# A change to a kernel

A Trainium2 kernel in Tile. Each change is traced through the code before it is run; then its result is given, and at the end why.

## The inputs

From the reference program:

~~~python
kernel_name = 'mk_gnn_resnorm_d1_gnn_160_9e9229'
def setup_inputs(seed: int = 0):
    np.random.seed(seed)
    _w = jnp.asarray
    def _rec_inputs():
        import jax
        import jax.numpy as jnp
        _gk = jax.random.key(seed)
        x = -1.686e-05 + 1 * jax.random.normal(jax.random.fold_in(_gk, 1), (50000, 160), jnp.float32)
        _s = jax.random.randint(jax.random.fold_in(_gk, 2), (800000,), 0, 50000, jnp.int32)
        _d = jax.random.randint(jax.random.fold_in(_gk, 3), (800000,), 0, 50000, jnp.int32)
        _loop = jnp.arange(50000, dtype=jnp.int32)
        src = jnp.concatenate([_s, _d, _loop])
        dst = jnp.concatenate([_d, _s, _loop])
        _o = jnp.argsort(dst, stable=True)
        src = src[_o]
        dst = dst[_o]
        edge_attr_4 = (-0.000107899 + 1.00008 * jax.random.normal(jax.random.fold_in(_gk, 11), (1650000, 4), jnp.float32))
        return x, src, dst, edge_attr_4
    x, src, dst, edge_attr_4 = _rec_inputs()
    def _L0_gnn_setup():
        import jax, jax.numpy as jnp
        import numpy as np
        N, E = (50000, 800000)
        MUL0, MUL1 = (64, 32)
        D = MUL0 + 3 * MUL1
        INV3 = float(1.0 / np.sqrt(3.0))
        INV6 = float(1.0 / np.sqrt(6.0))
        C0 = float(1.0 / np.sqrt(MUL0 + MUL1))
        C1 = float(np.sqrt(3.0 / (MUL0 + 2 * MUL1)))
        LIN_S = float(1.0 / np.sqrt(MUL0))
        LIN_V = float(1.0 / np.sqrt(MUL1))
        key = jax.random.key(seed)
        ks = jax.random.split(key, 10)
        x = jax.random.normal(ks[0], (N, D), dtype=jnp.float32)
        sh = jax.random.normal(ks[1], (E, 4), dtype=jnp.float32)
        edge_index = jax.random.randint(ks[2], (2, E), 0, N, dtype=jnp.int64)
        W1 = jax.random.normal(ks[3], (MUL0, MUL0), dtype=jnp.float32)
        W2 = jax.random.normal(ks[4], (MUL1, MUL0), dtype=jnp.float32)
        W3 = jax.random.normal(ks[5], (MUL0, MUL1), dtype=jnp.float32)
        W4 = jax.random.normal(ks[6], (MUL1, MUL1), dtype=jnp.float32)
        W5 = jax.random.normal(ks[7], (MUL1, MUL1), dtype=jnp.float32)
        Ws = jax.random.normal(ks[8], (MUL0, MUL0), dtype=jnp.float32)
        Wv = jax.random.normal(ks[9], (MUL1, MUL1), dtype=jnp.float32)
        return {'x': x, 'sh': sh, 'W1': W1, 'W2': W2, 'W3': W3, 'W4': W4, 'W5': W5, 'Ws': Ws, 'Wv': Wv, 'edge_index': edge_index}
    _L0_gnn_all = _L0_gnn_setup()
    _L0_gnn_in = {k: v for k, v in _L0_gnn_all.items() if k in ('W1', 'W2', 'W3', 'W4', 'W5', 'Ws', 'Wv', )}
    del _L0_gnn_all
    return {
        "x": x,
        "src": src,
        "dst": dst,
        "edge_attr_4": edge_attr_4,
        "L0_gnn_W1": _L0_gnn_in["W1"],
        "L0_gnn_W2": _L0_gnn_in["W2"],
        "L0_gnn_W3": _L0_gnn_in["W3"],
        "L0_gnn_W4": _L0_gnn_in["W4"],
        "L0_gnn_W5": _L0_gnn_in["W5"],
        "L0_gnn_Ws": _L0_gnn_in["Ws"],
        "L0_gnn_Wv": _L0_gnn_in["Wv"],
    }
~~~

## The kernel

This version passes the check below. Parts that the changes do not touch are left out, as marked.

~~~python
import math
from collections import deque
from contextlib import ExitStack
from functools import partial
import concourse.bass as bass
import concourse.tile as tile
from concourse import mybir
from concourse._compat import with_exitstack
from concourse.bass import ds
from concourse.masks import make_identity
F32 = mybir.dt.float32
I32 = mybir.dt.int32
BF16 = mybir.dt.bfloat16
U8 = mybir.dt.uint8
AF = mybir.ActivationFunctionType
ALU = mybir.AluOpType
AX = mybir.AxisListType
ET = mybir.EngineType
PSUM = bass.MemoryType.PSUM
LANDED = mybir.DependencyInfo(mybir.DependencyClass.Sync, mybir.DependencyReason.DATA)
P = 128
MUL0, MUL1 = 64, 32
D = MUL0 + 3 * MUL1
NK = 4
EPS = 1e-5
HALF = 0.5
# ... lines 27 to 30 left out
LIN_S = 1.0 / math.sqrt(MUL0)
LIN_V = 1.0 / math.sqrt(MUL1)
W = 32
QG = P // W
FB = P // NK
ND = D // FB
PG = 2
SG = 20
HEAD = 100
BP = 2
SB = 4
RP = 128
RS = 16
KM = 31
REST = 70
# ... lines 46 to 49 left out
    nb = n_nodes // nblk
    again = 9
    per_unit = P * n_nodes / n_edges
    group = max(g for g in range(1, 17)
                if g == 1 or (g + 0.2) * per_unit + 1 + 5 * math.sqrt(g * per_unit * per_unit / P) <= W)
# ... lines 55 to 59 left out
    rows = math.ceil((n_edges - eh) / row) + 2
# ... lines 61 to 65 left out
def tile_gnn_resnorm(ctx: ExitStack, tc: tile.TileContext, x, src, dst, attr, W1, W2, W3, W4, W5, Ws, Wv, out, n_edges):
    nc = tc.nc
    N = x.shape[0]
    NBLK, NB, GA, G, NU, NG, L, NH, NR, FAR = plan(N, n_edges)
    EH = NH * G * P
    degree = n_edges / N
    const = ctx.enter_context(tc.tile_pool(name="const", bufs=1))
    dram = ctx.enter_context(tc.tile_pool(name="dram", bufs=1, space=bass.MemoryType.DRAM))
    ident = const.tile([P, P], F32, name="ident")
    make_identity(nc, ident)
    eps_t = const.tile([P, 1], F32, name="eps_t")
    nc.gpsimd.memset(eps_t, EPS * HALF * HALF)
    slots = const.tile([P, P], F32, name="slots")
    nc.gpsimd.iota(slots, pattern=[[1, P]], base=0, channel_multiplier=0, allow_small_or_imprecise_dtypes=True)
    BWh = const.tile([D // 2, 2, NK, D], F32, name="BWh")
    BWk = const.tile([P, ND, D], F32, name="BWk")
    more = const.tile([1, 2], I32, name="more")
    src1 = src.rearrange("(e o) -> e o", o=1)
    xbytes = x.bitcast(U8).rearrange("n f -> (n f)")
    dst1 = dst.rearrange("(e o) -> e o", o=1)
    def weights(wp, psum):
        BS = wp.tile([MUL0, NK, D], F32, name="BS")
        BV = wp.tile([MUL1, 3, NK, D], F32, name="BV")
# ... lines 89 to 91 left out
        for name, w in (("W1", W1), ("W2", W2), ("W3", W3), ("W4", W4), ("W5", W5), ("Ws", Ws), ("Wv", Wv)):
            wsb[name] = wp.tile(list(w.shape), F32, name=name)
            nc.scalar.dma_start(wsb[name], w)
        def product(a, b):
            ra, ca = wsb[a].shape
            cb = wsb[b].shape[1]
            pt = psum.tile([ca, ra], F32, name="pt", tag="misc")
            nc.tensor.transpose(pt, wsb[a], ident[:ra, :ra])
            at = wp.tile([ca, ra], F32, name=f"{a}T")
            nc.vector.tensor_copy(at, pt)
            pp = psum.tile([ra, cb], F32, name="pp", tag="misc")
            nc.tensor.matmul(pp, at, wsb[b], start=True, stop=True)
            return pp
        def vec(rows, i):
            return rows[:, MUL0:D].rearrange("p (w i) -> p w i", i=3)[:, :, i]
        pp = product("W1", "Ws")
        nc.vector.tensor_scalar_mul(BS[:, 0, 0:MUL0], pp, C0 * LIN_S)
# ... lines 109 to 121 left out
        BVd = dram.tile([D, NK * D], F32, name="BVd")
# ... lines 123 to 128 left out
    def norm1(pool, ph, xt, n):
        y = pool.tile([P, D], F32, name="y")
        nc.vector.scalar_tensor_tensor(y[:n], ph, 0.0, xt, op0=ALU.max, op1=ALU.add)
        st = pool.tile([P, 6], F32, name="st")
        nc.vector.bn_stats(st[:n], y[:n])
        mv = pool.tile([P, 2], F32, name="mv")
        nc.vector.bn_aggr(mv[:n], st[:n])
        return y, mv
    def norm2(pool, mv, n):
        rstd = pool.tile([P, 1], F32, name="rstd")
        nc.scalar.activation(rstd[:n], mv[:n, 1:2], AF.Sqrt, bias=eps_t[:n])
        return rstd
    def norm3(o, y, mv, rstd, n):
        nc.vector.reciprocal(rstd[:n], rstd[:n])
        nc.vector.tensor_scalar(o[:n], y[:n], mv[:n, 0:1], rstd[:n], op0=ALU.subtract, op1=ALU.mult)
        return o
    def near(g):
        p = g * G * P
        return p / degree if p <= EH else EH / degree + (p - EH) / (degree - 1)
    nblocks = math.ceil(N / P)
    S = SB * P
    cuts = sorted({0, NH, NG} | {round(i * NG / 10 / SG) * SG for i in range(10)})
    parts = list(zip(cuts, cuts[1:]))
    offs = []
    for g0, g1 in parts:
        t = min((near(g) / N for g in range(g0, g1 + 1)), key=lambda t: abs(t - 0.5))
        offs.append(math.ceil(5 * math.sqrt(n_edges * max(0, t * (1 - t))) / (degree - 1) + 10))
    NSC = math.ceil(NG / SG)
    part_of = [next(i for i, (g0, g1) in enumerate(parts) if g0 <= s * SG < g1) for s in range(NSC)]
    off_of = [offs[i] for i in part_of]
    low = [max(math.floor(near(g)) - off_of[g // SG] - 1, 0) for g in range(NG)]
    low = [min(low[g:g + 2 * SG]) for g in range(NG)]
    high = [min(math.ceil(near(g)) + off_of[g // SG] + 1, N - 1) for g in range(NG)]
    seg_of = [n // S for n in low]
    NSEG = seg_of[-1] + 1
    assert seg_of == sorted(seg_of) and set(seg_of) == set(range(NSEG)) and NSEG * S >= nblocks * P
    TW = max(h - k * S for h, k in zip(high, seg_of)) + W
    first_of = [seg_of.index(k) for k in range(NSEG)]
    last_of = [max(g for g in range(NG) if low[g] < (b + 1) * P) for b in range(nblocks)]
    with tc.tile_pool(name="once", bufs=1) as once, tc.tile_pool(name="raw", bufs=2) as rawp, \
            tc.tile_pool(name="idx", bufs=2) as idxp, tc.tile_pool(name="rows", bufs=4) as rowp, \
            tc.tile_pool(name="ops", bufs=3) as op, tc.tile_pool(name="sums", bufs=3) as sump, \
            tc.tile_pool(name="ring", bufs=2) as ringp, tc.tile_pool(name="node", bufs=3) as np_, \
            tc.tile_pool(name="ahead", bufs=4) as aheadp, tc.tile_pool(name="outs", bufs=3) as outp, \
            tc.tile_pool(name="psC", bufs=1, space=PSUM) as psC, tc.tile_pool(name="psK", bufs=2, space=PSUM) as psK, \
            tc.tile_pool(name="psP", bufs=1, space=PSUM) as psP, tc.tile_pool(name="psA", bufs=3, space=PSUM) as psA, \
            tc.tile_pool(name="psM", bufs=1, space=PSUM) as psM, ExitStack() as later_pools:
        spotp, ownp = (later_pools.enter_context(tc.tile_pool(name=name, bufs=bufs))
                       for name, bufs in (("spot", 3), ("own", 2)))
        extremes = once.tile([P, 2, NSC], F32, name="extremes")
        count_ = once.tile([1, SG], F32, name="count")
        nc.gpsimd.iota(count_, pattern=[[1, SG]], base=0, channel_multiplier=0, allow_small_or_imprecise_dtypes=True)
        dev = once.tile([1, SG], F32, name="dev")
        nc.vector.memset(dev, 0.0)
        bank = psC.tile([P, 4, P], F32, name="bank")
        slotsP = bank[:, 0, :]
        nc.vector.tensor_copy(slotsP, slots)
        shareP, sumP = bank[:, 3, 64:64 + NK], bank[:, 3, 96:96 + BP * P // W]
        dq, loads = nc.sync, nc.scalar
        begun = []
        def load(s):
            q = loads if s else dq
            g0 = s * SG
            n = (min(NG, g0 + SG) - g0) * G
            if g0 >= NH:
                p0 = g0 * G * P - EH
                r6 = rawp.tile([P, P, 2 + NK], F32, name="r6")
                q.dma_start(r6[:n].rearrange("u p c -> u (p c)"),
                             edges[0, p0 * (2 + NK):(p0 + n * P) * (2 + NK)].rearrange("(u q) -> u q", u=n))
                return s, n, None, r6[:n, :, 0], r6[:n, :, 1], r6[:n, :, 2:]
            e = slice(g0 * G * P, (g0 * G + n) * P)
            ri = rawp.tile([P, 2, P], I32, name="ri")
            ra = rawp.tile([P, P, NK], F32, name="ra")
            q.dma_start(ri[:n, 0, :], src1[e].rearrange("(u p) o -> u (p o)", p=P))
            q.dma_start(ri[:n, 1, :], dst1[e].rearrange("(u p) o -> u (p o)", p=P))
            q.dma_start(ra[:n].rearrange("u p k -> u (p k)"), attr[e].rearrange("(u p) k -> u (p k)", p=P))
            return s, n, ri, None, None, ra[:n]
        def cast(loaded):
            s, n, ri, sf, df, af = loaded
            if ri is not None:
                rf = rawp.tile([P, 2, P], F32, name="rf")
                begun.append(nc.scalar.copy(rf[:n], ri[:n]))
                sf, df = rf[:n, 0, :], rf[:n, 1, :]
            return s, n, sf, df, af
        spot_of, spots_of, ring = {}, {}, {}
        def aim(s, ng, baseB):
            gs, off = slice(s * SG, s * SG + ng), off_of[s]
            g0, g1 = parts[part_of[s]]
            each = near(g0 + 1) - near(g0)
            center = idxp.tile([1, SG], I32, name="center")
            nc.vector.tensor_scalar(center, count_, each, near(g0) + (gs.start - g0) * each, op0=ALU.mult, op1=ALU.add)
            to = idxp.tile([1, SG], F32, name="to")
            nc.vector.scalar_tensor_tensor(to[:, :ng], center[:, :ng], float(-off), baseB[0:1, :ng], op0=ALU.add, op1=ALU.max)
            nc.vector.scalar_tensor_tensor(to[:, :ng], center[:, :ng], float(off), to[:, :ng], op0=ALU.add, op1=ALU.min)
            off_ = idxp.tile([1, SG], F32, name="off_")
            nc.vector.tensor_tensor(off_[:, :ng], baseB[0:1, :ng], to[:, :ng], op=ALU.not_equal)
            nc.vector.tensor_tensor(dev[:, :ng], dev[:, :ng], off_[:, :ng], op=ALU.add)
            spot = spotp.tile([1, SG], I32, name="spot")
            for k in sorted(set(seg_of[gs])):
                u = [g - gs.start for g in range(gs.start, gs.stop) if seg_of[g] == k]
                r = slice(u[0], u[-1] + 1)
                nc.vector.tensor_scalar(spot[:, r], to[:, r], float(-k * S), 0.0, op0=ALU.add, op1=ALU.max)
            spots_of[s] = spot
        def find(g):
            if g not in spot_of:
                s, u = g // SG, g % SG
                n = min(SG // 2, NG - g)
                _, v = nc.values_load_multi_w_load_instructions(
                    spots_of[s][0:1, u:u + n], engines=[ET.DVE], min_val=0, max_val=TW - W,
                    skip_runtime_bounds_check_because="held within bounds")
                for i in range(n):
                    k = seg_of[g + i]
                    spot_of[g + i] = nc.s_assert_within(v[i], low[g + i] - k * S, high[g + i] - k * S,
                                                        skip_runtime_bounds_check_because="held within bounds")
            return spot_of.pop(g)
        def place(cast_):
            s, n, sf, df, af = cast_
            ng = n // G
            first = idxp.tile([P, SG], F32, name="first")
            nc.vector.tensor_scalar(first[:n], starts[:n], df[:, 0:1], None, op0=ALU.mult)
            yield 1
            nc.tensor.matmul(bank[:, 3, :ng], ones[:n], first[:n, :ng], start=True, stop=True)
            baseB = idxp.tile([P, SG], F32, name="baseB")
            nc.vector.tensor_scalar(baseB[:, :ng], bank[:, 3, :ng], float(N - 1), None, op0=ALU.min)
            aim(s, ng, baseB)
            yield 1
            pi = bank[:, 1:3, :]
            nc.tensor.transpose(pi[:, 0, :n], sf, ident[:n, :n])
            nc.tensor.transpose(pi[:, 1, :n], df, ident[:n, :n])
            yield 1.5
            pk = psK.tile([P, NK, P], F32, name="pk")
            for k in range(NK):
                begun.append(nc.tensor.transpose(pk[:, k, :n], af[:, :, k], ident[:n, :n]))
                yield 0.75
            si = idxp.tile([P, P], I32, name="si")
            nc.vector.tensor_scalar(si[:, :n], pi[:, 0, :n], 0.0, float(N - 1), op0=ALU.max, op1=ALU.min)
            rel = idxp.tile([P, P], F32, name="rel")
            nc.vector.scalar_tensor_tensor(
                rel[:, :n].rearrange("p (g j) -> p g j", j=G), pi[:, 1, :n].rearrange("p (g j) -> p g j", j=G),
                float(N - 1), baseB[:, :ng].unsqueeze(2).to_broadcast([P, ng, G]),
                op0=ALU.min, op1=ALU.subtract)
            nc.vector.tensor_reduce(extremes[:, 0, s:s + 1], rel[:, :n], axis=AX.X, op=ALU.min)
            begun.append(nc.vector.tensor_reduce(extremes[:, 1, s:s + 1], rel[:, :n], axis=AX.X, op=ALU.max))
            placed[s] = si, rel, pk
        def gather(placed, u, n):
            xg = rowp.tile([P, PG * G, D], F32, name="xg")
            for j in range(n):
                nc.gpsimd.indirect_dma_start(
                    out=xg[:, j, :], out_offset=None, in_=x,
                    in_offset=bass.IndirectOffsetOnAxis(ap=placed[0][:, u + j:u + j + 1], axis=0))
            return [xg[:, j, :] for j in range(n)]
        def spread(placed, u, n):
            si, rel, pk = placed
            hot = op.tile([P, PG * G, W], F32, name="hot")
            nc.vector.tensor_tensor(hot[:, :n], slotsP[:, 0:W].unsqueeze(1).to_broadcast([P, n, W]),
                                    rel[:, u:u + n].unsqueeze(2).to_broadcast([P, n, W]), op=ALU.is_equal)
            ha = op.tile([P, PG * G, NK, W], F32, name="ha")
            nc.vector.tensor_tensor(ha[:, :n], hot[:, :n].unsqueeze(2).to_broadcast([P, n, NK, W]),
                                    pk[:, :, u:u + n].rearrange("p k u -> p u k").unsqueeze(3)
                                    .to_broadcast([P, n, NK, W]), op=ALU.mult)
            return ha
        written = {"misc": [], "ps": []}
        def fresh(kind):
            written[kind].append([])
        def wrote(kind, ins):
            ws = written[kind]
            for old in ws[-4] if kind == "ps" and len(ws) > 3 else []:
                tc.declare_no_dep(ins.ins, old, reason="its reader has waited for it")
            ws[-1].append(ins.ins)
            return ins
        def group_sums(p, rows, ha):
            ps = psA.tile([P, PG, D], F32, name="ps")
            fresh("ps")
            for j, xr in enumerate(rows):
                mm = nc.tensor.matmul(ps[:, j // G, :], ha[:, j].rearrange("p k w -> p (k w)"), xr,
                                      start=j % G == 0, stop=j % G == G - 1)
                if j % G == 0:
                    wrote("ps", mm)
                else:
                    written["ps"][-1].append(mm.ins)
                yield ps
        def turn_sums(p, ps):
            s, g, ng = pairs[p]
            at = sump.tile([P, PG, ND, W], F32, name="sums")
            nc.vector.transpose(at[:, :ng], ps[:, :ng].rearrange("p g (b f) -> p g b f", f=FB))
            for i in range(ng):
                k = seg_of[g + i]
                if k and g + i == first_of[k]:
# ... lines 317 to 320 left out
                here = ring[k][:, :, ds(find(g + i), W)]
                nc.vector.tensor_tensor(here, here, at[:, i], op=ALU.add)
        halves = ((0, L // 2), (L // 2, L))
        C = 2 + NK
        npacks = math.ceil(NR / RP)
        real = math.ceil((n_edges - EH) / L)
        LW = math.ceil(L / W) * W
        def row_start(r):
            lo, hi = (math.floor(r * L * (1 - 1 / degree)) - 2 * FAR - 2, math.ceil(r * L * (1 - 1 / degree)) + 2 * FAR + 2)
            return (max(lo, 0), hi if r else 0), (max(math.floor((EH + r * L) / degree) - FAR - 2, 0),
                                                  math.ceil((EH + r * L) / degree) + FAR + 2)
        edges = dram.tile([1, (row_start(NR - 1)[0][1] + L) * C], F32, name="edges")
        selves = dram.tile([1, (row_start(NR - 1)[1][1] + W) * NK], F32, name="selves")
        edge_bytes = edges.bitcast(U8).rearrange("o f -> (o f)")
        self_bytes = selves.bitcast(U8).rearrange("o f -> (o f)")
        rows_stored = [0]
        def row_table(tmp):
            NT = npacks * RP
            raw = tmp.tile([1, NT], I32, name="raw")
            at = tmp.tile([1, NT], F32, name="at")
            node = tmp.tile([1, NT], F32, name="node")
            nc.vector.memset(raw[:, NR:], 0)
            with nc.allow_non_contiguous_dma(reason="one number of each row"):
                dq.dma_start(raw[:, :NR], dst[EH:EH + NR * L].rearrange("(o r e) -> o r e", o=1, e=L)[:, :, 0])
            nz = math.ceil((row_start(0)[1][1] + W) / P)
            zeros = tmp.tile([P, nz * NK], F32, name="zeros")
            nc.vector.memset(zeros, 0.0)
            dq.dma_start(selves[0, 0:P * nz * NK].rearrange("(p f) -> p f", p=P), zeros)
            nc.gpsimd.iota(at, pattern=[[L, NT]], base=0, channel_multiplier=0, allow_small_or_imprecise_dtypes=True)
            most, least = math.ceil(EH / degree) + FAR, max(math.floor(EH / degree) - FAR, 0)
            nc.vector.tensor_scalar(node, raw, float(N), float(-most), op0=ALU.min, op1=ALU.add)
            nc.vector.scalar_tensor_tensor(node, at, 1 / degree, node, op0=ALU.mult, op1=ALU.min)
            nc.vector.tensor_scalar(node, node, float(most - least), None, op0=ALU.add)
            nc.vector.scalar_tensor_tensor(node, at, 1 / degree, node, op0=ALU.mult, op1=ALU.max)
            nc.vector.tensor_scalar(node, node, float(least), None, op0=ALU.add)
            nc.vector.tensor_copy(spots[:, :NT], node)
            nc.vector.tensor_copy(node, spots[:, :NT])
            nc.vector.scalar_tensor_tensor(at, at, node[:, 0:1], node, op0=ALU.add, op1=ALU.subtract)
            moved = raw.bitcast(F32)
            nc.vector.scalar_tensor_tensor(moved[:, :NR], raw[:, :NR], float(N), node[:, :NR],
                                           op0=ALU.min, op1=ALU.subtract)
            nc.vector.tensor_reduce(strayed[0:1, 0:1], moved[:, :NR], axis=AX.X, op=ALU.min)
            nc.vector.tensor_reduce(strayed[0:1, 1:2], moved[:, :NR], axis=AX.X, op=ALU.max)
            by_round = spots.rearrange("o (c j t i) -> o c j t i", c=npacks, j=RS, t=2)
            for t, (what, width) in enumerate(((at, C), (node, NK))):
                nc.vector.tensor_scalar(by_round[:, :, :, t, :],
                                        what.rearrange("o (c i j) -> o c j i", c=npacks, j=RS), float(4 * width), None,
                                        op0=ALU.mult)
        def pack(c):
# ... lines 370 to 374 left out
            def read():
                T["pri"] = pri = packp.tile([P, 2, L + 1], I32, name="pri")
                T["pra"] = pra = packp.tile([P, LW, NK], F32, name="pra")
                loads.dma_start(pri[:n, 0, :L], src1[e].rearrange("(r e) o -> r (e o)", e=L))
                loads.dma_start(pri[:n, 1, :L], dst1[e].rearrange("(r e) o -> r (e o)", e=L))
                loads.dma_start(pri[:n, 1, L:], dst1[e0 + L:e0 + L + n * L].rearrange("(r e) o -> r (e o)", e=L)[:, 0:1])
                loads.dma_start(pra[:n, :L].rearrange("r e k -> r (e k)"), attr[e].rearrange("(r e) k -> r (e k)", e=L))
            def begin():
                T["prow"] = rows = packp.tile([P, L + 1, C], F32, name="prow")
# ... lines 384 to 386 left out
                T["marks"] = psP.tile([P, 512], F32, name="marks")
                T["cum"] = packp.tile([P, L + 1], F32, name="cum")
                T["hit"] = packp.tile([P, L], F32, name="hit")
                T["mine"] = packp.tile([P, W, NK], F32, name="mine")
# ... lines 391 to 395 left out
            def count(h, a, e):
                rows, m, cum, hit = T["prow"], T["marks"][:n], T["cum"], T["hit"][:, a:e]
                q = slice(0, e - a)
                nc.scalar.copy(m[:, q], T["pri"][:n, 0, a:e])
                nc.vector.tensor_tensor(hit[:n, q], m[:, q], rows[:n, a:e, 1], op=ALU.is_equal)
                nc.vector.tensor_tensor(m[:, q], m[:, q], rows[:n, a + 1:e + 1, 1], op=ALU.not_equal)
                nc.vector.tensor_tensor(m[:, q], m[:, q], hit[:n, q], op=ALU.mult)
                nc.vector.tensor_tensor_scan(cum[:n, a + 1:e + 1], m[:, q], limit[:n].to_broadcast([n, e - a]),
                                             cum[:n, a:a + 1], op0=ALU.add, op1=ALU.min)
            def mark(h, a, e):
                rows, m, cum, far = T["prow"], T["marks"][:n], T["cum"], T["far"]
                q = slice(0, e - a)
                nc.vector.scalar_tensor_tensor(m[:, q], cum[:n, a:e], float(KM), m[:, q], op0=ALU.is_lt, op1=ALU.mult)
                nc.vector.scalar_tensor_tensor(far[:n, a:e], m[:, q], 0.0, cum[:n, a + 1:e + 1],
                                               op0=ALU.is_equal, op1=ALU.mult)
                nc.vector.tensor_tensor(m[:, q], m[:, q], cum[:n, a + 1:e + 1], op=ALU.mult)
            def examine(h, a, e):
                rows, m, wk = T["prow"], T["marks"][:n], T["hit"][:, a:e]
                q = slice(0, e - a)
                col = slice(2 * c + h, 2 * c + h + 1)
                nc.vector.scalar_tensor_tensor(wk[:n, q], rows[:n, a:e, 1], rows[:n, 0, 1:2], m[:, q],
                                               op0=ALU.subtract, op1=ALU.subtract)
                nc.vector.scalar_tensor_tensor(wk[:n, q], wk[:n, q], 1.0, m[:, q], op0=ALU.add, op1=ALU.mult)
                nc.vector.tensor_reduce(packed[:n, 0, col], wk[:n, q], axis=AX.X, op=ALU.min)
                nc.vector.tensor_reduce(packed[:n, 1, col], wk[:n, q], axis=AX.X, op=ALU.max)
            def aim(h, a, e):
                m, to = T["marks"][:n], T["hit"].bitcast(I32)[:n, a:e]
                q = slice(0, e - a)
                nc.vector.tensor_tensor(to, place_[:n, a:e], m[:, q], op=ALU.subtract)
                nc.vector.tensor_scalar(to, to, W - 1, W, op0=ALU.bitwise_and, op1=ALU.bitwise_or)
                nc.vector.scalar_tensor_tensor(to, m[:, q], 0.0, to, op0=ALU.is_gt, op1=ALU.mult)
            for h, (a, e_) in enumerate(halves):
                steps += [partial(f, h, a, e_) for f in (count, mark, examine, aim)]
            def close():
                rows, cum = T["prow"], T["cum"]
                nc.vector.scalar_tensor_tensor(counts[:n, 0, c:c + 1], cum[:n, L:L + 1], rows[:n, 0, 1:2], rows[:n, L, 1:2],
                                               op0=ALU.add, op1=ALU.subtract)
                f = max(0, min(n, real - 1 - r0))
                if f:
                    nc.vector.tensor_copy(counts[:f, 1, c:c + 1], cum[:f, L:L + 1])
            steps.append(close)
            def shift(b, far, what, last):
                d = 1 << b
                less, m = T["less"], T["marks"]
                mi = m[:n].bitcast(I32)
                for a, e in halves:
# ... lines 442 to 453 left out
                    yield
            def moves(far, what, all_):
                bits = KM.bit_length()
                for b in range(bits):
                    yield from shift(b, T[far].bitcast(I32), T[what], b == bits - 1 and not all_)
            def pick(a, e):
                m = T["marks"][:n, 0:e - a]
                nc.vector.tensor_scalar(m, T["hit"].bitcast(I32)[:n, a:e], float(W), None, op0=ALU.is_equal)
                pra = T["pra"][:n, a:e]
                nc.vector.tensor_tensor(pra, pra, m.unsqueeze(2).to_broadcast([n, e - a, NK]), op=ALU.mult)
            def collect():
                nc.vector.tensor_reduce(T["mine"][:n], T["pra"][:n].rearrange("p (m w) k -> p w k m", w=W),
                                        axis=AX.X, op=ALU.add)
            for far, what, all_ in (("hit", "pra", True), ("far", "prow", False)):
                g = moves(far, what, all_)
                steps += [partial(next, g, None)] * (4 * KM.bit_length() - (0 if all_ else 2))
                if all_:
                    steps += [partial(pick, a, e_) for a, e_ in halves] + [collect]
            steps += [None, None]
            steps += [None, None]
            def store(head, j):
                m = len(range(j, n, RS))
                if not m:
                    return
                ni = RP // RS
                i0 = (c * RS + j) * 2 * ni
# ... lines 480 to 483 left out
                for i in range(m):
                    p = j + i * RS
                    (lo, hi), (nlo, nhi) = row_start(r0 + p)
                    v = nc.s_assert_within(spot[i], lo * 4 * C, hi * 4 * C,
                                           skip_runtime_bounds_check_because="held within bounds")
                    put(edge_bytes, v, T["prow"][p:p + 1, :W if head else L, :])
                    if r0 + p < real:
                        v = nc.s_assert_within(spot[ni + i], nlo * 4 * NK, nhi * 4 * NK,
                                               skip_runtime_bounds_check_because="held within bounds")
                        put(self_bytes, v, T["mine"][p:p + 1, :W // 2 if head else W, :])
            def put(mem, at, what):
                size = 4 * what.shape[1] * what.shape[2]
                dq.dma_start(mem[ds(at, size)].rearrange("(o f) -> o f", o=1),
                             what.bitcast(U8).rearrange("p e c -> p (e c)"))
            def stored():
                rows_stored[0] = r0 + n
            for head, j in [(False, j) for j in range(RS)] + [(True, 0)]:
                steps += [partial(store, head, j), None]
            return steps + [stored] + [None] * REST
        def rows_of(b):
            nb = min(P, N - b * P)
            return nb, slice(b * P, b * P + nb)
        def together(b):
            bs = list(range(b // BP * BP, min(nblocks, b // BP * BP + BP)))
            return bs if all(rows_of(i)[0] == P for i in bs) else [b]
        def ahead(bs):
            nb = rows_of(bs[0])[0]
            n0, n1 = rows_of(bs[0])[1].start, rows_of(bs[-1])[1].stop
            xt = aheadp.tile([P, BP, D], F32, name="xt")
            loads.dma_start(xt[:nb, :len(bs)], x[n0:n1, :].rearrange("(h n) d -> n h d", h=len(bs)))
            return [(xt[:, h],) for h in range(len(bs))]
        def begin_segment(k):
            ring[k] = ringp.tile([P, ND, TW], F32, name="ring")
            own = own_blocks(k)
            end = min((own[-1][-1] + 1) * P, nblocks * P) - k * S if own else 0
            nc.vector.memset(ring[k][:, :, end:], 0.0)
        def own_blocks(k):
            if min((k + 1) * S, N) <= row_start(0)[1][0]:
                return []
            return [list(range(b, min(b + BP, nblocks))) for b in range(k * SB, min((k + 1) * SB, nblocks), BP)]
        def ask_own(k, bs, got, part):
            n0, n1 = rows_of(bs[0])[1].start, rows_of(bs[-1])[1].stop
            assert rows_stored[0] == NR or row_start(rows_stored[0])[1][0] >= n1
            n = n1 - n0
            nq = next(q for q in range(math.ceil(n / W), n + 1) if n % q == 0)
            m = n // nq
            assert nq <= BP * P // W
            if part == 0:
                xr = ownp.tile([P, BP * P // W, D], F32, name="xr")
                sa = ownp.tile([P, BP * P // W, NK], F32, name="sa")
# ... lines 534 to 537 left out
            xr, sa, _ = got
            r = slice(part * W, part * W + m)
            loads.dma_start(xr[r, :nq].rearrange("p q d -> p (q d)"), x[n0:n1, :].rearrange("(w q) d -> w (q d)", q=nq))
            shares = selves[0, n0 * NK:n1 * NK].rearrange("(w f) -> w f", w=m)
            if m < W:
                loads.dma_start(sa[r, :nq].rearrange("p q k -> p (q k)"), shares)
            elif part == 0:
                loads.dma_start(sa[:, :nq].rearrange("p q k -> p (q k)"),
                                shares.unsqueeze(0).to_broadcast([NK, W, nq * NK]))
        def set_own(k, bs, got):
            xr, sa, nq = got
            nc.vector.tensor_tensor(sa[:, :nq], sa[:, :nq], shareP.unsqueeze(1).to_broadcast([P, nq, NK]), op=ALU.mult)
            nc.vector.tensor_reduce(sumP[:, :nq], sa[:, :nq], axis=AX.X, op=ALU.add)
            nc.vector.tensor_tensor(xr[:, :nq], xr[:, :nq], sumP[:, :nq].unsqueeze(2).to_broadcast([P, nq, D]), op=ALU.mult)
            c0 = bs[0] * P - k * S
            c1 = (bs[-1] + 1) * P - k * S
            assert c0 + nq * W <= TW
            nc.vector.transpose(ring[k][:, :, c0:c0 + nq * W].rearrange("p b (w q) -> p q b w", q=nq),
                                xr[:, :nq].rearrange("p q (b f) -> p q b f", f=FB))
            if c0 + nq * W < c1:
                nc.vector.memset(ring[k][:, :, c0 + nq * W:c1], 0.0)
        def block(b, xt, ph):
            nb, row = rows_of(b)
            k, c0 = b // SB, b % SB * P
            for i in range(ND):
                wrote("misc", nc.tensor.matmul(ph[:nb], ring[k][:, i, c0:c0 + nb], BWk[:, i, :],
                                               start=i == 0, stop=i == ND - 1))
                yield 1
            return norm1(np_, ph[:nb], xt[:nb], nb)
        pairs = [(s, g, min(PG, NG - g, (s + 1) * SG - g)) for s in range(NSC)
                 for g in range(s * SG, min(NG, (s + 1) * SG), PG)]
        ones = once.tile([P, P], F32, name="ones")
        nc.vector.memset(ones, 1.0)
        starts = once.tile([P, SG], F32, name="starts")
        nc.gpsimd.iota(starts, pattern=[[G, SG]], base=0, channel_multiplier=-1, allow_small_or_imprecise_dtypes=True)
        nc.vector.tensor_scalar(starts, starts, 0.0, None, op0=ALU.is_equal)
        placed = {}
        for _ in place(cast(load(0))):
            pass
        first_ones = [begun[0].ins, begun[-2].ins, begun[-1].ins]
        strayed = once.tile([P, 2], F32, name="strayed")
        nc.vector.memset(strayed, 0.0)
        spots = once.tile([1, 2 * npacks * RP], I32, name="spots")
        limit = once.tile([P, 1], F32, name="limit")
        nc.vector.memset(limit, float(KM))
        quarter = once.tile([P, NK], F32, name="quarter")
        of_k = once.tile([P, NK], F32, name="of_k")
        nc.gpsimd.iota(quarter, pattern=[[-W, NK]], base=0, channel_multiplier=1, allow_small_or_imprecise_dtypes=True)
        nc.vector.tensor_scalar(of_k, quarter, 0.0, None, op0=ALU.is_ge)
        nc.vector.scalar_tensor_tensor(shareP, quarter, float(W), of_k, op0=ALU.is_lt, op1=ALU.mult)
        none = once.tile([P, 1], I32, name="none")
        nc.vector.memset(none, 0)
        packed = once.tile([P, 2, 2 * npacks], F32, name="packed")
        counts = once.tile([P, 2, npacks], F32, name="counts")
        nc.vector.memset(packed, 0.0)
        nc.vector.memset(counts[:, 0], 0.0)
        nc.vector.memset(counts[:, 1], float(W))
        place_ = once.tile([P, L], F32, name="place")
        later = {}
        tasks, credit = deque(), [0.0]
        def after_pair(p, f, *args):
            later.setdefault(p, []).append((f, args))
        def hand_over(p):
            for f, args in later.pop(p, []):
                tasks.append((f, args))
        def work(more_):
            credit[0] = min(credit[0] + more_, more_)
            while tasks and credit[0] > 0:
                if isinstance(tasks[0], tuple):
                    f, args = tasks[0]
                    tasks[0] = f(*args) or iter(())
                cost = next(tasks[0], None)
                if cost is None:
                    tasks.popleft()
                else:
                    credit[0] -= cost
        of_nodes, resid, rstds, outs, sums_of = {}, {}, {}, {}, {}
        def do_ahead(b):
            bs = together(b)
            if b == bs[0]:
                of_nodes.update(zip(bs, ahead(bs)))
        def do_block(b):
            bs = together(b)
            if b == bs[0]:
                sums_of[b] = psM.tile([P, BP, D], F32, name="phb", tag="misc")
                fresh("misc")
            resid[b] = yield from block(b, *of_nodes.pop(b), sums_of[bs[0]][:, b - bs[0]])
        def do_root(b):
            rstds[b] = norm2(np_, resid[b][1], rows_of(b)[0])
        def do_store(b):
            bs = together(b)
            if b == bs[0]:
                outs[b] = outp.tile([P, BP, D], F32, name="o")
            norm3(outs[bs[0]][:, b - bs[0]], *resid.pop(b), rstds.pop(b), rows_of(b)[0])
        def do_send(b):
            bs = together(b)
            if b == bs[-1]:
                n0, n1 = rows_of(bs[0])[1].start, rows_of(b)[1].stop
                loads.dma_start(out[n0:n1, :].rearrange("(h n) d -> n h d", h=len(bs)),
                             outs.pop(bs[0])[:rows_of(b)[0], :len(bs)])
        def do_cast(s):
            raws[s] = cast(raws[s])
        def do_place(s):
            yield from place(raws.pop(s))
        def flag(i, most):
            return nc.values_load(more[0:1, i:i + 1], min_val=0, max_val=most,
                                  skip_runtime_bounds_check_because="0 or the number of passes")
        def examine_all():
            checks = ((extremes[:, 0], ALU.min, 0.0, ALU.is_lt), (extremes[:, 1], ALU.max, W - 1.0, ALU.is_gt),
# ... lines 647 to 651 left out
            worst = once.tile([P, len(checks)], F32, name="worst")
            wrong = once.tile([P, len(checks)], F32, name="wrong")
            nc.vector.memset(wrong, 0.0)
            for i, (what, op, limit, cmp) in enumerate(checks):
                r = slice(0, what.shape[0])
                nc.vector.tensor_reduce(worst[r, i:i + 1], what, axis=AX.X, op=op)
                nc.vector.tensor_scalar(wrong[r, i:i + 1], worst[r, i:i + 1], float(limit), None, op0=cmp)
            bad = once.tile([P, 1], F32, name="bad")
            nc.vector.tensor_reduce(bad, wrong, axis=AX.X, op=ALU.max)
            pb = psM.tile([1, 1], F32, name="pb", tag="misc")
            fresh("misc")
            nc.tensor.matmul(pb, bad, ones[:, 0:1], start=True, stop=True)
            nc.vector.tensor_scalar(more[:, 0:1], pb, 1.0, None, op0=ALU.min)
            nc.vector.tensor_scalar(more[:, 1:2], pb, 1.0, float(NB), op0=ALU.min, op1=ALU.mult)
        def read_flags():
            flags.extend((flag(0, 1), flag(1, NB)))
        START = 2
# ... lines 669 to 672 left out
        for i in range(npacks):
            first = next(s for s in range(NH // SG, NSC)
                         if min(NG, (s + 1) * SG) * G * P - EH > row_start(i * RP)[0][0])
            own = next((k for k in range(NSEG) if min((k + 1) * S, N) > row_start(i * RP)[1][0] and own_blocks(k)), NSEG - 1)
            due.append(min((first - 1) * per - 1, first_of[own] // PG - 9))
            packs.append(pack(i))
# ... lines 679 to 695 left out
        for p, (s, g, ng) in enumerate(pairs):
# ... lines 697 to 725 left out
            if p == START - 2:
                with ExitStack() as behind, tc.tile_pool(name="begin", bufs=1) as beginp:
# ... lines 728 to 730 left out
            if p == START - 1:
                with ExitStack() as behind, tc.tile_pool(name="table", bufs=1) as tablep:
# ... lines 733 to 737 left out
                packp = later_pools.enter_context(tc.tile_pool(name="pack", bufs=1))
# ... lines 739 to 744 left out
    JU = NU // P
    mm_d = dram.tile([2, NU], F32, name="mm_d")
    tab_d = dram.tile([2, NB], I32, name="tab_d")
    tab = const.tile([1, 2, NB], I32, name="tab")
    base = const.tile([P, NB], F32, name="base")
    CB = math.ceil(NB / P)
    while NB % CB:
        CB += 1
    PB = NB // CB
    SEG = JU * max(s for s in range(1, 17) if P % s == 0)
    once_more, blocks = flags
    with tc.tile_pool(name="up", bufs=1) as up, tc.tile_pool(name="us", bufs=2) as us, tc.For_i(0, once_more, 1):
        nc.gpsimd.iota(base, pattern=[[NBLK, NB]], base=0, channel_multiplier=0, allow_small_or_imprecise_dtypes=True)
        dall = up.tile([P, JU, P], I32, name="dall")
        mm = up.tile([P, 2, JU], F32, name="mm")
# ... lines 760 to 763 left out
        lob = up.tile([PB, CB], F32, name="lob")
        hib = up.tile([PB, CB], F32, name="hib")
        nc.gpsimd.iota(lob, pattern=[[NBLK, CB]], base=0, channel_multiplier=NBLK * CB,
                       allow_small_or_imprecise_dtypes=True)
        nc.gpsimd.iota(hib, pattern=[[NBLK, CB]], base=NBLK, channel_multiplier=NBLK * CB,
                       allow_small_or_imprecise_dtypes=True)
        nseg = NU // SEG
        far = up.tile([PB, 2, CB, nseg], F32, name="far2")
        for s in range(nseg):
            seg = us.tile([PB, 2, SEG], F32, name="seg")
            nc.sync.dma_start(seg, mm_d[:, s * SEG:(s + 1) * SEG].unsqueeze(0).to_broadcast([PB, 2, SEG]))
            num = us.tile([PB, 2, SEG], F32, name="num")
# ... lines 776 to 779 left out
            for c in range(CB):
                hit = us.tile([PB, SEG], F32, name="hit")
                nc.vector.tensor_scalar(hit, seg[:, 1], lob[:, c:c + 1], None, op0=ALU.is_ge)
                nc.vector.scalar_tensor_tensor(hit, seg[:, 0], hib[:, c:c + 1], hit, op0=ALU.is_lt, op1=ALU.mult)
                at = us.tile([PB, 2, SEG], F32, name="at")
                nc.vector.tensor_mul(at, num, hit.unsqueeze(1).to_broadcast([PB, 2, SEG]))
                nc.vector.tensor_reduce(far[:, :, c, s], at, axis=AX.X, op=ALU.max)
        ends = up.tile([PB, 2, CB], F32, name="ends")
        nc.vector.tensor_reduce(ends, far, axis=AX.X, op=ALU.max)
        f = up.tile([PB, CB], F32, name="f")
        nc.vector.tensor_scalar(f, ends[:, 0], -1.0, float(NU), op0=ALU.mult, op1=ALU.add)
        nc.vector.tensor_tensor(f, f, ends[:, 1], op=ALU.min)
        ti = up.tile([PB, 2, CB], I32, name="ti")
# ... lines 793 to 796 left out
    def table(row, b):
        return nc.values_load(tab[0:1, row, ds(b, 1)], engines=mybir.ALL_ENGINES, min_val=0, max_val=NU - GA + 1,
                              skip_runtime_bounds_check_because="computed here, as a number of units")
    with tc.tile_pool(name="edges2", bufs=2) as ep, tc.tile_pool(name="ops2", bufs=2) as op, \
            tc.tile_pool(name="node2", bufs=1) as np_, tc.tile_pool(name="psA2", bufs=2, space=PSUM) as psA, \
            tc.tile_pool(name="psF2", bufs=1, space=PSUM) as psF:
        with tc.For_i(0, blocks, 1) as b:
            u0 = table(0, b)
            u1 = table(1, b)
            acc = np_.tile([NBLK, NK, D], F32, name="acc")
            nc.vector.memset(acc, 0.0)
            with tc.For_i(u0, u1, GA) as u:
                u = nc.s_assert_within(u, 0, NU - GA, skip_runtime_bounds_check_because="below u1")
                s_t = ep.tile([P, GA], I32, name="s_t")
                d_t = ep.tile([P, GA], I32, name="d_t")
                a_t = ep.tile([P, GA, NK], F32, name="a_t")
# ... lines 813 to 816 left out
                rel = ep.tile([P, GA], F32, name="rel2")
                nc.vector.tensor_scalar(rel, d_t, base[:, ds(b, 1)], None, op0=ALU.subtract)
                xg = op.tile([P, GA, D], F32, name="xg2")
# ... lines 820 to 823 left out
                hot = op.tile([P, GA, NBLK], F32, name="hotb")
                nc.vector.tensor_tensor(hot, slots[:, :NBLK].unsqueeze(1).to_broadcast([P, GA, NBLK]),
                                        rel.unsqueeze(2).to_broadcast([P, GA, NBLK]), op=ALU.is_equal)
                xa = op.tile([P, GA, NK, D], F32, name="xa")
                nc.vector.tensor_mul(xa, xg.unsqueeze(2).to_broadcast([P, GA, NK, D]),
                                     a_t.unsqueeze(3).to_broadcast([P, GA, NK, D]))
                ps = psA.tile([NBLK, 2, 512], F32, name="ps2")
# ... lines 831 to 837 left out
            for h in range(2):
                pt = psF.tile([D // 2, NK, P], F32, name="pt2")
                for k in range(NK):
                    nc.tensor.transpose(pt[:, k, :NBLK], acc[:, k, h * (D // 2):(h + 1) * (D // 2)], ident[:NBLK, :NBLK])
                at = np_.tile([D // 2, NK, NBLK], F32, name=f"ac{h}")
                nc.scalar.copy(at, pt[:, :, :NBLK])
                parts.append(at)
            ph = psF.tile([NBLK, D], F32, name="ph2")
# ... lines 846 to 851 left out
            xt = np_.tile([NBLK, D], F32, name="xt2")
            nc.scalar.dma_start(xt, x[row, :])
            y, mv = norm1(np_, ph, xt, NBLK)
            o = np_.tile([P, D], F32, name="o")
            norm3(o, y, mv, norm2(np_, mv, NBLK), NBLK)
            nc.scalar.dma_start(out[row, :], o[:NBLK])
_WEIGHTS = ["L0_gnn_W1", "L0_gnn_W2", "L0_gnn_W3", "L0_gnn_W4", "L0_gnn_W5", "L0_gnn_Ws", "L0_gnn_Wv"]
def kernel(**inputs):
# ... lines 860 to 863 left out
    src, dst, attr = (np.asarray(inputs[k]) for k in ("src", "dst", "edge_attr_4"))
# ... lines 865 to 875 left out
    args = [nc.dram_tensor(name, a.shape, mybir.dt.from_np(a.dtype), kind="ExternalInput").ap()
            for name, a in arrays.items()]
    out = nc.dram_tensor("out_0", x.shape, F32, kind="ExternalOutput").ap()
# ... lines 879 to 883 left out
~~~

## The check

Each version is built for the chip and then run in the instruction-level simulator with its race detector on. The run must end, and the outputs must be finite and agree with the reference within bounds. A version can fail by a data race, a semaphore race, a deadlock, NaN or inf, wrong values, a read of memory that it has not written, or a refusal by the build. The simulator fills memory that was never written with NaN and refuses most reads of bytes that still belong to an earlier tile. Tile gives a tile its slot at its first write; tiles of one tag take their slots in the order in which the code first writes them, while other ready work may be reordered; a deadlock over slots is found when the kernel is built.

## Change 1, to the kernel above

~~~diff
--- before.py
+++ after.py
@@ -187,29 +187,47 @@
         dq, loads = nc.sync, nc.scalar
         begun = []
         def load(s):
-            q = loads if s else dq
+            qs = [loads] * NK if s else [dq, loads] * (NK // 2)
             g0 = s * SG
-            n = (min(NG, g0 + SG) - g0) * G
+            ng = min(NG, g0 + SG) - g0
+            n = ng * G
+            nb = next(b for b in range(math.ceil(n / W), n + 1) if n % b == 0)
+            nl = n // nb
+            def fetch(to, what, c):
+                rows = what.rearrange("(l b q) -> l b q", l=nl, b=nb)
+                for i, q in enumerate(qs):
+                    q.dma_start(to(slice(i * W, i * W + nl)), rows[:, :, i * W * c:(i + 1) * W * c])
+            def fetch_first(to, what, at, c):
+                firsts = what.rearrange("(g q) -> g q", g=ng)[:, at:at + 1]
+                with nc.allow_non_contiguous_dma(reason="one number of each group"):
+                    for i, q in enumerate(qs):
+                        q.dma_start(to[i * W:i * W + ng], firsts)
             if g0 >= NH:
                 p0 = g0 * G * P - EH
-                r6 = rawp.tile([P, P, 2 + NK], F32, name="r6")
-                q.dma_start(r6[:n].rearrange("u p c -> u (p c)"),
-                             edges[0, p0 * (2 + NK):(p0 + n * P) * (2 + NK)].rearrange("(u q) -> u q", u=n))
-                return s, n, None, r6[:n, :, 0], r6[:n, :, 1], r6[:n, :, 2:]
+                r6 = rawp.tile([P, P // W, W, 2 + NK], F32, name="r6")
+                fd = rawp.tile([P, 1], F32, name="fd")
+                e = edges[0, p0 * (2 + NK):(p0 + n * P) * (2 + NK)]
+                fetch_first(fd, e, 1, 2 + NK)
+                fetch(lambda r: r6[r, :nb].rearrange("l b e c -> l b (e c)"), e, 2 + NK)
+                return s, n, nb, None, None, fd, r6[:, :nb, :, 0:2].rearrange("p b e c -> p c b e"), r6[:, :nb, :, 2:]
             e = slice(g0 * G * P, (g0 * G + n) * P)
-            ri = rawp.tile([P, 2, P], I32, name="ri")
-            ra = rawp.tile([P, P, NK], F32, name="ra")
-            q.dma_start(ri[:n, 0, :], src1[e].rearrange("(u p) o -> u (p o)", p=P))
-            q.dma_start(ri[:n, 1, :], dst1[e].rearrange("(u p) o -> u (p o)", p=P))
-            q.dma_start(ra[:n].rearrange("u p k -> u (p k)"), attr[e].rearrange("(u p) k -> u (p k)", p=P))
-            return s, n, ri, None, None, ra[:n]
+            ri = rawp.tile([P, 2, P // W, W], I32, name="ri")
+            ra = rawp.tile([P, P // W, W, NK], F32, name="ra")
+            fi = rawp.tile([P, 1], I32, name="fi")
+            fetch(lambda r: ri[r, 0, :nb], src1[e].rearrange("e o -> (e o)"), 1)
+            fetch(lambda r: ri[r, 1, :nb], dst1[e].rearrange("e o -> (e o)"), 1)
+            fetch_first(fi, dst1[e].rearrange("e o -> (e o)"), 0, 1)
+            fetch(lambda r: ra[r, :nb].rearrange("l b e k -> l b (e k)"), attr[e].rearrange("e k -> (e k)"), NK)
+            return s, n, nb, ri, fi, None, None, ra[:, :nb]
         def cast(loaded):
-            s, n, ri, sf, df, af = loaded
+            s, n, nb, ri, fi, fd, ef, af = loaded
             if ri is not None:
-                rf = rawp.tile([P, 2, P], F32, name="rf")
-                begun.append(nc.scalar.copy(rf[:n], ri[:n]))
-                sf, df = rf[:n, 0, :], rf[:n, 1, :]
-            return s, n, sf, df, af
+                rf = rawp.tile([P, 2, P // W, W], F32, name="rf")
+                fd = rawp.tile([P, 1], F32, name="fd")
+                nc.scalar.copy(fd, fi)
+                begun.append(nc.scalar.copy(rf[:, :, :nb], ri[:, :, :nb]))
+                ef = rf[:, :, :nb]
+            return s, n, nb, fd, ef, af
         spot_of, spots_of, ring = {}, {}, {}
         def aim(s, ng, baseB):
             gs, off = slice(s * SG, s * SG + ng), off_of[s]
@@ -242,24 +260,20 @@
                                                         skip_runtime_bounds_check_because="held within bounds")
             return spot_of.pop(g)
         def place(cast_):
-            s, n, sf, df, af = cast_
+            s, n, nb, fd, ef, af = cast_
             ng = n // G
-            first = idxp.tile([P, SG], F32, name="first")
-            nc.vector.tensor_scalar(first[:n], starts[:n], df[:, 0:1], None, op0=ALU.mult)
-            yield 1
-            nc.tensor.matmul(bank[:, 3, :ng], ones[:n], first[:n, :ng], start=True, stop=True)
-            baseB = idxp.tile([P, SG], F32, name="baseB")
-            nc.vector.tensor_scalar(baseB[:, :ng], bank[:, 3, :ng], float(N - 1), None, op0=ALU.min)
+            baseB = idxp.tile([P, W], F32, name="baseB")
+            nc.vector.transpose(baseB, fd.to_broadcast([P, W]))
+            nc.vector.tensor_scalar(baseB[:, :ng], baseB[:, :ng], float(N - 1), None, op0=ALU.min)
             aim(s, ng, baseB)
             yield 1
             pi = bank[:, 1:3, :]
-            nc.tensor.transpose(pi[:, 0, :n], sf, ident[:n, :n])
-            nc.tensor.transpose(pi[:, 1, :n], df, ident[:n, :n])
-            yield 1.5
+            nc.vector.transpose(pi[:, :, :nb * W].rearrange("p c (l b) -> p c b l", b=nb), ef)
+            yield 1
             pk = psK.tile([P, NK, P], F32, name="pk")
-            for k in range(NK):
-                begun.append(nc.tensor.transpose(pk[:, k, :n], af[:, :, k], ident[:n, :n]))
-                yield 0.75
+            begun.append(nc.vector.transpose(pk[:, :, :nb * W].rearrange("p k (l b) -> p k b l", b=nb),
+                                             af.rearrange("p b e k -> p k b e")))
+            yield 1
             si = idxp.tile([P, P], I32, name="si")
             nc.vector.tensor_scalar(si[:, :n], pi[:, 0, :n], 0.0, float(N - 1), op0=ALU.max, op1=ALU.min)
             rel = idxp.tile([P, P], F32, name="rel")
@@ -568,9 +582,6 @@
                  for g in range(s * SG, min(NG, (s + 1) * SG), PG)]
         ones = once.tile([P, P], F32, name="ones")
         nc.vector.memset(ones, 1.0)
-        starts = once.tile([P, SG], F32, name="starts")
-        nc.gpsimd.iota(starts, pattern=[[G, SG]], base=0, channel_multiplier=-1, allow_small_or_imprecise_dtypes=True)
-        nc.vector.tensor_scalar(starts, starts, 0.0, None, op0=ALU.is_equal)
         placed = {}
         for _ in place(cast(load(0))):
             pass
~~~

### Trace

1. The hunks in order.
 - `load`: new queue list `qs`; `nb`, `nl`; `fetch` and `fetch_first`; tiles `r6`, `ri`, `ra` reshaped; new tags `fd`, `fi` in `rawp` (2 slots).
 - `cast`: copies `fi` to `fd`, and `ri[:, :, :nb]` to `rf[:, :, :nb]`, over all 128 partitions.
 - `place`: the ones-matmul becomes `nc.vector.transpose(baseB, fd.to_broadcast([P, W]))`; the six TensorE transposes become two VectorE transposes into `bank[:, 1:3]` and `pk`.
 - Setup: `starts` is removed.

2. Sizes. `per_unit` = 128·50000/1650000 = 3.879. For g = 6: 6.2·3.879 + 1 + 5·sqrt(0.705) = 29.2, within 32; for g = 7 it is about 33.5. So `group` is 6; `plan` is partly left out, and G = 6 is the working value. A full chunk has ng = 20, n = 120, nb = 4, nl = 30.

3. Is the mapping right? Unit u = l·4+b. `fetch` puts edges 32i..32i+31 of unit u at partition 32i+l, block b. A 32×32 transpose moves element (32i+l, b, e) to partition 32i+e, block b, place l. The output view `(l b) -> b l` with b = 4 sends this to column l·4+b = u. First: u = 0 goes to column 0. Middle: u = 61 is l = 15, b = 1, column 61. Last: u = 119 is l = 29, b = 3, column 119. Edge p = 32i+e lands on partition p, as before. The values in columns 0..119 are right.

4. Is `baseB` right? The broadcast input has column j equal to `fd` for every j, so output (32i+r, j) = fd[32i+j]. `fetch_first` puts group g's first destination at partition 32i+g for every quadrant i, using `at` = 1 in the six-word records and 0 in `dst`. The old `starts` selected unit G·g, the same edge. Columns 0..19 match.

5. Are the operands legal? The outputs `pi` and `pk` are fp32 in PSUM; the Trainium skill's PSUM page lets VectorE write 4-byte dtypes there. The VectorE page says its transpose works on 32×32 blocks, which is the layout used. Each view has three free dimensions, like the one in `turn_sums`. `bank` and `pk` are 2 KiB each, one bank. No TensorE instruction writes either any more, so the change adds no collision of engines on those banks.

6. Can nb pass P // W = 4? For n = 102 or 114 the search gives 6, beyond the tile. Full chunks give 4. The last chunk depends on NG: ceil(1650000/768) = 2149 would leave ng = 9, n = 54, nb = 2, nl = 27. The line that sets NG is left out, so no fault is drawn from 102 or 114.

7. Slots. `fd` is written in `load` for the tail and in `cast` for the head, sharing one tag. At the border, load(5) may write `fd` before cast(4). Two slots hold these two, and the slot of chunk 3 is released by its `baseB` transpose, which is VectorE work that does not wait on load(5). The schedule of the calls is left out; the printed lines show no cycle. Space: r6 is 4·32·6·4 = 3072 bytes as before; the additions are a few small columns.

8. `first_ones = [begun[0].ins, begun[-2].ins, begun[-1].ins]`. `begun` is now the copy, the `pk` transpose and the reduce, so all three indices exist; the second is now VectorE work. Its use is left out. `ones` is still made, and `starts` has no other printed user.

9. Who writes every byte that the new full-partition reads cover? In chunk 0, `fetch` writes `slice(i * W, i * W + nl)` with nl = 30: partitions 0..29, 32..61, 64..93 and 96..125. Partitions 30, 31, 62, 63, 94, 95, 126 and 127 of `ri` and `ra` get nothing. `fetch_first` writes only 20 partitions per quadrant of `fi`, leaving 20..31 and their like.

10. Are those partitions read? `nc.scalar.copy(fd, fi)` reads all 128 of `fi`. `nc.scalar.copy(rf[:, :, :nb], ri[:, :, :nb])` reads all 128 of `ri`. The `pk` transpose takes `af` = `ra[:, :nb]`, all 128 as well. No printed memset touches `fi`, `ri`, `ra`, `r6` or `fd`. The old code bounded these reads with `[:n]`: `ri[:n]`, `ra[:n]`, `first[:n]`. Those bounds went with the change.

11. Does anything use the stray results? They land in `baseB` columns 20..31 and in `pi` and `pk` columns 120..127. `si`, `rel` and the reductions use `:n`, `aim` uses `:ng`, and `spread` takes u below n. So the stray values do not reach an output, and wrong numbers are not the expected symptom. The reads themselves still happen, in the first chunk, on every schedule: `fi` partition 20 is read with no writer.

12. Does it get worse with slot reuse? In the tail, `r6` and `fd` slots are reused. If the last chunk has ng = 9, `fetch` writes 27 partitions per quadrant while the transpose reads 32. Partitions 27..29 then hold the bytes of an earlier full `r6`. `fd` partitions 9..19 would likewise hold an older tile's numbers. The check refuses most reads of bytes that still belong to an earlier tile. This repeats the defect of step 9 with stale bytes.

13. Weighing. The mapping, the first-destination broadcast and the PSUM rules hold. The fault met first is the read of partitions that no DMA wrote, beginning with `fi` and `ri` in chunk 0 and followed by `ra` in the `pk` transpose. It is certain on every schedule. The stale read in a short last chunk comes later and rests on NG. Doubt remains because the stray columns are never consumed: a simulator that only tracks values would let unwritten NaN pass there. The forecast is a failure by reading memory never written or still another tile's.

Verdict before the run: it reads memory that it has not written, or goes out of bounds (chance of passing: 23 in 100).

### Result

The version read memory that it had not written, or went out of bounds.

~~~text
RuntimeError: Attempt to read data for sbuf tensor ri_134 (id: 16) accessed memory that's partially uninitialized
~~~

## Trying a fix

Steps 9 and 10 found it: `ri_134` (id 16) is `ri`, read over 128 partitions after 30 per quadrant arrived. `fi`, `ra`, `r6` and the tail's `fd` repeat the slip. Whole-tile memsets before the DMAs supply the missing rows while keeping the block transposes.

~~~diff
--- before.py
+++ after.py
@@ -207,4 +207,6 @@
                 r6 = rawp.tile([P, P // W, W, 2 + NK], F32, name="r6")
                 fd = rawp.tile([P, 1], F32, name="fd")
+                nc.vector.memset(r6, 0.0)
+                nc.vector.memset(fd, 0.0)
                 e = edges[0, p0 * (2 + NK):(p0 + n * P) * (2 + NK)]
                 fetch_first(fd, e, 1, 2 + NK)
@@ -215,4 +217,7 @@
             ra = rawp.tile([P, P // W, W, NK], F32, name="ra")
             fi = rawp.tile([P, 1], I32, name="fi")
+            nc.vector.memset(ri, 0)
+            nc.vector.memset(ra, 0.0)
+            nc.vector.memset(fi, 0)
             fetch(lambda r: ri[r, 0, :nb], src1[e].rearrange("e o -> (e o)"), 1)
             fetch(lambda r: ri[r, 1, :nb], dst1[e].rearrange("e o -> (e o)"), 1)
~~~

Every byte read by the copies and transposes is now written in its own tile, also in a short last chunk, and the DMAs overwrite the zeros on rows that count. No space is added. The new risk is VectorE work waiting on slots of earlier chunks, with the call schedule left out. A later fault in the transposes, which this stop hid, is also possible; neither has printed evidence, so passing is more likely. Chance of passing: 77 in 100.

The patched version passed the check.

The pass confirms that defined bytes in the missing rows suffice; no chip ran the patched version. It ends the refused read with the change kept, but no printed user takes the values of the rows that it fills, so it only quiets the check. The price is order: each chunk's loads into these tiles wait for a VectorE memset that also clears rows the DMAs overwrite. The lines for `r6` and `fd`, and those for `ri`, `ra` and `fi`, passed together: the message vouches only for the memset of `ri`, and the need for the others rests on the code.

## Why change 1 failed

The deciding rule is the check's own: a read by a ScalarE copy or a VectorE transpose may not cover bytes that were never written, whether or not its result is used. Before the change, the `[:n]` bounds kept each read to partitions that its DMA had filled.

The stray columns stop short of every printed user, and the transposes only move values, so by the code a chip would not be harmed (not run).

The trace in hindsight. The forecast was right. Steps 9 and 10 hold and decided it. The result shows that the simulator objects to unwritten bytes even when nothing consumes them, which closes the doubt of step 13. The `fi` read of step 11 is not the one reported; the copy of `ri` was likely run first. Step 7's border at chunk 5 and step 12's short last chunk rest on left-out values of NH and NG. The patched version clears each loaded tile before its DMAs, so step 12's refusal cannot arise there.

To carry over. When a load is re-laid or its readers lose a bound such as `[:n]`, count the bytes that are written in each tile, here the partitions per 32-partition block, and compare them with what each reader covers.
